# Top-4 neighbour scan writing its results directly, and a new way of carrying run-time semaphore waits

A Trainium2 kernel in raw Bass, reviewed for correctness before it was run.

## The reference

~~~python
import numpy as np
import jax
import jax.numpy as jnp
def _softmax(x, axis=-1):
    return jax.nn.softmax(x, axis=axis)
def _gelu(x):
    return jax.nn.gelu(x, approximate=True)
def _silu(x):
    return jax.nn.silu(x)
def _sigmoid(x):
    return jax.nn.sigmoid(x)
def _layernorm(x, axis=-1, eps=1e-05):
    m = jnp.mean(x, axis=axis, keepdims=True)
    v = jnp.var(x, axis=axis, keepdims=True)
    return (x - m) / jnp.sqrt(v + eps)
def _scatter_add(tgt, idx, src, axis=0):
    return tgt.at[idx].add(src)
def _segment_sum(src, seg, n):
    return jax.ops.segment_sum(src, seg, n)
kernel_name = 'mk_adj_preln_d4_adj_r2_f5057c'
def setup_inputs(seed: int=0):
    np.random.seed(seed)
    _w = jnp.asarray
    def _rec_inputs():
        import jax
        import jax.numpy as jnp
        _gk = jax.random.key(seed)
        x = -0.0005207 + 1.001 * jax.random.normal(jax.random.fold_in(_gk, 1), (4096, 128), jnp.float32)
        _w = (1.0 + jnp.arange(4096, dtype=jnp.float32)) ** (-0.5)
        _w = _w / _w.mean()
        _pij = jnp.clip(0.000976562 * _w[:, None] * _w[None, :], 0.0, 1.0)
        _a = jax.random.uniform(jax.random.fold_in(_gk, 2), (4096, 4096)) < _pij
        _a = jnp.logical_or(_a, jnp.eye(4096, dtype=bool))
        _af = _a.astype(jnp.float32)
        _af = _af * jax.random.uniform(jax.random.fold_in(_gk, 3), (4096, 4096), jnp.float32, 0.05, 1)
        adj = _af
        return (x, adj)
    x, adj = _rec_inputs()
    def _L0_gnn_setup():
        import jax, jax.numpy as jnp
        import numpy as np
        IN_DIM = 128
        OUT_DIM = 128
        N = 8192
        key = jax.random.key(seed)
        k_x, k_adj, k_w, k_b = jax.random.split(key, 4)
        x = jax.random.normal(k_x, (N, IN_DIM), dtype=jnp.float32)
        adj = jax.random.uniform(k_adj, (N, N), dtype=jnp.float32)
        bound = 1.0 / np.sqrt(2 * IN_DIM)
        W = jax.random.uniform(k_w, (OUT_DIM, 2 * IN_DIM), dtype=jnp.float32, minval=-bound, maxval=bound)
        b = jax.random.uniform(k_b, (OUT_DIM,), dtype=jnp.float32, minval=-bound, maxval=bound)
        return {'x': x, 'adj': adj, 'W': W, 'b': b}
    _L0_gnn_all = _L0_gnn_setup()
    _L0_gnn_in = {k: v for k, v in _L0_gnn_all.items() if k in ('W', 'b')}
    del _L0_gnn_all
    def _L1_gnn_setup():
        import jax, jax.numpy as jnp
        import numpy as np
        EPS = 1e-12
        key = jax.random.key(seed)
        k1, k2, k3, k4 = jax.random.split(key, 4)
        N, F_IN, F_OUT = (4096, 128, 128)
        x = jax.random.normal(k1, (N, F_IN), dtype=jnp.float32)
        adj = jax.random.uniform(k2, (N, N), dtype=jnp.float32)
        gain = float(np.sqrt(2.0))
        limit = gain * float(np.sqrt(6.0 / (F_IN + F_OUT)))
        W = jax.random.uniform(k3, (F_OUT, F_IN), dtype=jnp.float32, minval=-limit, maxval=limit)
        b = jax.random.uniform(k4, (F_OUT,), dtype=jnp.float32, minval=-1.0 / np.sqrt(F_IN), maxval=1.0 / np.sqrt(F_IN))
        return {'x': x, 'adj': adj, 'W': W, 'b': b}
    _L1_gnn_all = _L1_gnn_setup()
    _L1_gnn_in = {k: v for k, v in _L1_gnn_all.items() if k in ('W', 'b')}
    del _L1_gnn_all
    def _L2_gnn_setup():
        import jax, jax.numpy as jnp
        import numpy as np
        N, DIM = (8192, 128)
        def _gru_cell(x, h, W_ih, W_hh, b_ih, b_hh):
            gi = x @ W_ih.T + b_ih
            gh = h @ W_hh.T + b_hh
            i_r, i_z, i_n = jnp.split(gi, 3, axis=-1)
            h_r, h_z, h_n = jnp.split(gh, 3, axis=-1)
            r = jax.nn.sigmoid(i_r + h_r)
            z = jax.nn.sigmoid(i_z + h_z)
            n = jnp.tanh(i_n + r * h_n)
            return (1.0 - z) * n + z * h
        key = jax.random.key(seed)
        ks = jax.random.split(key, 8)
        states = jax.random.normal(ks[0], (N, DIM), dtype=jnp.float32)
        adj = jax.random.uniform(ks[1], (N, N), dtype=jnp.float32)
        s = 1.0 / np.sqrt(DIM)
        W_msg = jax.random.uniform(ks[2], (DIM, DIM), minval=-s, maxval=s, dtype=jnp.float32)
        b_msg = jax.random.uniform(ks[3], (DIM,), minval=-s, maxval=s, dtype=jnp.float32)
        W_ih = jax.random.uniform(ks[4], (3 * DIM, DIM), minval=-s, maxval=s, dtype=jnp.float32)
        W_hh = jax.random.uniform(ks[5], (3 * DIM, DIM), minval=-s, maxval=s, dtype=jnp.float32)
        b_ih = jax.random.uniform(ks[6], (3 * DIM,), minval=-s, maxval=s, dtype=jnp.float32)
        b_hh = jax.random.uniform(ks[7], (3 * DIM,), minval=-s, maxval=s, dtype=jnp.float32)
        return {'states': states, 'adj': adj, 'W_msg': W_msg, 'b_msg': b_msg, 'W_ih': W_ih, 'W_hh': W_hh, 'b_ih': b_ih, 'b_hh': b_hh}
    _L2_gnn_all = _L2_gnn_setup()
    _L2_gnn_in = {k: v for k, v in _L2_gnn_all.items() if k in ('W_msg', 'b_msg', 'W_ih', 'W_hh', 'b_ih', 'b_hh')}
    del _L2_gnn_all
    def _L3_gnn_setup():
        import jax, jax.numpy as jnp
        import numpy as np
        def _lap_mul(A, x):
            d = 1.0 / jnp.sqrt(jnp.sum(A, axis=-1))
            return d[:, None] * (A @ (d[:, None] * x))
        key = jax.random.key(seed)
        k1, k2, k3, k4, k5, k6 = jax.random.split(key, 6)
        N, D_IN, D_OUT = (2048, 128, 128)
        x = jax.random.normal(k1, (N, D_IN), dtype=jnp.float32)
        A = jax.random.uniform(k2, (N, N), dtype=jnp.float32)
        s1 = 1.0 / np.sqrt(D_IN)
        W1 = jax.random.uniform(k3, (D_IN, D_OUT), minval=-s1, maxval=s1, dtype=jnp.float32)
        b1 = jax.random.uniform(k4, (D_OUT,), minval=-s1, maxval=s1, dtype=jnp.float32)
        W2 = jax.random.uniform(k5, (D_IN, D_OUT), minval=-s1, maxval=s1, dtype=jnp.float32)
        b2 = jax.random.uniform(k6, (D_OUT,), minval=-s1, maxval=s1, dtype=jnp.float32)
        return {'x': x, 'A': A, 'W1': W1, 'b1': b1, 'W2': W2, 'b2': b2, 'sigma': 1, 'k': 4}
    _L3_gnn_all = _L3_gnn_setup()
    _L3_gnn_in = {k: v for k, v in _L3_gnn_all.items() if k in ('W1', 'b1', 'W2', 'b2')}
    del _L3_gnn_all
    return {'x': x, 'adj': adj, 'L0_gnn_W': _L0_gnn_in['W'], 'L0_gnn_b': _L0_gnn_in['b'], 'L1_gnn_W': _L1_gnn_in['W'], 'L1_gnn_b': _L1_gnn_in['b'], 'L2_gnn_W_msg': _L2_gnn_in['W_msg'], 'L2_gnn_b_msg': _L2_gnn_in['b_msg'], 'L2_gnn_W_ih': _L2_gnn_in['W_ih'], 'L2_gnn_W_hh': _L2_gnn_in['W_hh'], 'L2_gnn_b_ih': _L2_gnn_in['b_ih'], 'L2_gnn_b_hh': _L2_gnn_in['b_hh'], 'L3_gnn_W1': _L3_gnn_in['W1'], 'L3_gnn_b1': _L3_gnn_in['b1'], 'L3_gnn_W2': _L3_gnn_in['W2'], 'L3_gnn_b2': _L3_gnn_in['b2']}
def reference(x, adj, L0_gnn_W, L0_gnn_b, L1_gnn_W, L1_gnn_b, L2_gnn_W_msg, L2_gnn_b_msg, L2_gnn_W_ih, L2_gnn_W_hh, L2_gnn_b_ih, L2_gnn_b_hh, L3_gnn_W1, L3_gnn_b1, L3_gnn_W2, L3_gnn_b2):
    import jax
    import jax.numpy as jnp
    def _L0_gnn_ref(x, adj, W, b):
        import jax, jax.numpy as jnp
        import numpy as np
        IN_DIM = 128
        OUT_DIM = 128
        N = 8192
        h_N = jnp.matmul(adj, x)
        h_cat = jnp.concatenate([x, h_N], axis=-1)
        out = jnp.maximum(jnp.einsum('nd,od->no', h_cat, W) + b, 0.0)
        return out
    def _L1_gnn_ref(x, adj, W, b):
        import jax, jax.numpy as jnp
        import numpy as np
        EPS = 1e-12
        N = adj.shape[0]
        a = adj + jnp.eye(N, dtype=adj.dtype)
        dinv = jax.lax.rsqrt(jnp.sum(a, axis=-1))
        a = a * dinv[:, None] * dinv[None, :]
        h = a @ x
        h = h @ W.T + b
        norm = jnp.linalg.norm(h, axis=1, keepdims=True)
        return h / jnp.maximum(norm, EPS)
    def _L2_gnn_ref(states, adj, W_msg, b_msg, W_ih, W_hh, b_ih, b_hh):
        import jax, jax.numpy as jnp
        import numpy as np
        N, DIM = (8192, 128)
        def _gru_cell(x, h, W_ih, W_hh, b_ih, b_hh):
            gi = x @ W_ih.T + b_ih
            gh = h @ W_hh.T + b_hh
            i_r, i_z, i_n = jnp.split(gi, 3, axis=-1)
            h_r, h_z, h_n = jnp.split(gh, 3, axis=-1)
            r = jax.nn.sigmoid(i_r + h_r)
            z = jax.nn.sigmoid(i_z + h_z)
            n = jnp.tanh(i_n + r * h_n)
            return (1.0 - z) * n + z * h
        agg = adj @ states
        msg = jax.nn.relu(agg @ W_msg.T + b_msg)
        return _gru_cell(msg, states, W_ih, W_hh, b_ih, b_hh)
    def _L3_gnn_ref(x, A, W1, b1, W2, b2, sigma, k):
        import jax, jax.numpy as jnp
        import numpy as np
        def _lap_mul(A, x):
            d = 1.0 / jnp.sqrt(jnp.sum(A, axis=-1))
            return d[:, None] * (A @ (d[:, None] * x))
        z = _lap_mul(A, x) @ W1 + b1
        z = jax.nn.leaky_relu(z, negative_slope=0.1)
        sq = jnp.sum(z * z, axis=-1)
        d2 = sq[:, None] + sq[None, :] - 2.0 * (z @ z.T)
        d2 = jnp.maximum(d2, 0.0)
        S = jnp.sqrt(d2 + 1e-10)
        S = jnp.exp(-S / (2.0 * sigma))
        order = jnp.argsort(-S, axis=-1)
        ranks = jnp.argsort(order, axis=-1)
        S = jnp.where(ranks < k, S, 0.0)
        A2 = S + A
        out = _lap_mul(A2, x) @ W2 + b2
        return out
    h = jnp.maximum(_layernorm(x, axis=-1), 0.0)
    x = x + _L0_gnn_ref(h, adj, L0_gnn_W, L0_gnn_b)
    h = jnp.maximum(_layernorm(x, axis=-1), 0.0)
    x = x + _L1_gnn_ref(h, adj, L1_gnn_W, L1_gnn_b)
    h = jnp.maximum(_layernorm(x, axis=-1), 0.0)
    x = x + _L2_gnn_ref(h, adj, L2_gnn_W_msg, L2_gnn_b_msg, L2_gnn_W_ih, L2_gnn_W_hh, L2_gnn_b_ih, L2_gnn_b_hh)
    h = jnp.maximum(_layernorm(x, axis=-1), 0.0)
    x = x + _L3_gnn_ref(h, adj, L3_gnn_W1, L3_gnn_b1, L3_gnn_W2, L3_gnn_b2, 1, 4)
    return x
_drawn_inputs = setup_inputs
def setup_inputs(seed=0):
    import zlib
    import numpy as np
    out = dict(_drawn_inputs(seed))
    spreads = {}
    factors = {'L1_gnn_b': 7.298,
     'L2_gnn_b_msg': 6.082,
     'L2_gnn_b_ih': 2.765,
     'L2_gnn_b_hh': 4.309,
     'L3_gnn_b1': 2.743}
    for name, (base, spread) in spreads.items():
        noise = np.random.default_rng([zlib.crc32(name.encode()), seed]).standard_normal(out[name].shape)
        drawn = base * np.exp(spread * noise) if base else spread * noise
        out[name] = jnp.asarray(drawn.astype(out[name].dtype))
    for name, factor in factors.items():
        out[name] = (out[name] * factor).astype(out[name].dtype)
    return out
~~~

## The kernel before

This version passed the check below.

~~~python
import concourse.bass as bass
from concourse import mybir
from contextlib import ExitStack
P = 128
N = 4096
BLK = 512
TPB = BLK // P
NB = N // BLK
NT = N // P
LAYERS = 5
SLOTS = 4
STREAMED = NB - 1
TOPK = 4
GSLOTS = 4
(IDENT, W_SELF, W_NEIGH, W_L1, W_MSG, W_IR, W_IZ, W_IN, W_HR, W_HZ, W_HN, W_LAP1, W_LAP2,
 ROW_L1, ROW_LAP1, ROW_LAP2) = range(16)
(C_L0, C_MSG, C_IR, C_IZ, C_IN, C_HR, C_HZ, C_HN) = range(8)
PACK = 16 * P + 8
class Steps:
    def __init__(self, eng, sem):
        self.eng, self.sem, self.base, self.n = eng, sem, 0, 0
    def add(self, ins):
        ins.then_inc(self.sem, 1)
        self.n += 1
    def value(self):
        return self.base + self.n
    def settle(self):
        self.eng.wait_ge(self.sem, self.value())
    def turn(self, base):
        self.base, self.n = base, 0
def streamed(m):
    return (m - 1) % SLOTS, (m - 1) // SLOTS
USES = [sum(1 for m in range(1, NB) if streamed(m)[0] == s) for s in range(SLOTS)]
def loaded_value(q, m):
    s, u = streamed(m)
    return 16 * (USES[s] * q + u + 1)
def previous_use(q, m):
    s, u = streamed(m)
    if u:
        return STREAMED * q + m - SLOTS
    return STREAMED * (q - 1) + 1 + s + SLOTS * (USES[s] - 1)
def gnn_stack(nc, x_in, at_in, pack_in, scaled_rows, out):
    fp32, bf16, u32 = mybir.dt.float32, mybir.dt.bfloat16, mybir.dt.uint32
    ALU, ACT = mybir.AluOpType, mybir.ActivationFunctionType
    ctx = ExitStack()
    with ctx:
        def sb(name, shape, dt=fp32):
            return ctx.enter_context(nc.sbuf_tensor(name, shape, dt))
        def sem(name):
            return ctx.enter_context(nc.semaphore(name))
        X = sb("X", [P, NB, TPB, P])
        G_even = sb("G_even", [P, NB, TPB, P])
        G_odd = sb("G_odd", [P, NB, TPB, P])
        G_last = sb("G_last", [P, NB, TPB, P])
        HT = sb("HT", [P, NB, BLK])
        resident = sb("resident", [P, NB, TPB, BLK])
        ring = sb("ring", [P, SLOTS, TPB, BLK])
        pack = sb("pack", [P, PACK])
        colsum = sb("colsum", [P, TPB, BLK])
        rows_T = sb("rows_T", [P, BLK])
        gate_z = colsum[:, 2, :]
        cand = colsum[:, 3, :]
        nat = sb("nat", [P, TPB, P])
        hn = sb("hn", [P, TPB, P])
        gate_r = hn[:, :, :].rearrange("p t f -> p (t f)")
        hTs = sb("hTs", [P, BLK])
        stats = sb("stats", [P, TPB, 6])
        meanvar = sb("meanvar", [P, TPB, 2])
        std = sb("std", [P, TPB])
        rstd = sb("rstd", [P, TPB])
        degree = sb("degree", [P, NB, TPB])
        deg_pair = sb("deg_pair", [P, 2, TPB])
        deg_root = sb("deg_root", [P, 2, TPB])
        inv_root = sb("inv_root", [P, NB, 2, TPB])
        ssum = sb("ssum", [P, TPB])
        norm = sb("norm", [P, TPB])
        neg_sq = sb("neg_sq", [P, NT])
        sq_aug = colsum[0:3, :, :].bitcast(bf16).rearrange("p t (b n) -> p (t b) n", n=BLK)
        part_hi = sb("part_hi", [3, BLK], bf16)
        part_mid = sb("part_mid", [3, BLK], bf16)
        rest = sb("rest", [3, BLK])
        mixed = sb("mixed", [3, BLK])
        ones3 = sb("ones3", [3, P], bf16)
        halves = sb("halves", [P, 3])
        ones = sb("ones", [P, 1])
        eps_ln = sb("eps_ln", [P, 1])
        eps_d2 = sb("eps_d2", [P, 1])
        gate_bias = sb("gate_bias", [P, 2])
        best = rows_T[:, 0:NT * 8].rearrange("p (t e) -> p t e", e=8)
        best_at = sb("best_at", [P, NT, 8], u32)
        found = sb("found", [P, 2, 8])
        found_at = sb("found_at", [P, 2, 8], u32)
        picks = sb("picks", [P, GSLOTS, TOPK], u32)
        simil = sb("simil", [P, NT, TOPK])
        deg2 = sb("deg2", [P, NT])
        root2 = sb("root2", [P, NT])
        d2inv = sb("d2inv", [P, NT])
        ps = ctx.enter_context(nc.psum_tensor("ps", [P, 8, BLK], fp32))
        TB, GB, AUX = 2, 3, 4
        scores = [G_even, G_odd]
        landing = G_odd[:, :, :, :]
        near = G_even
        w = lambda i: pack[:, i * P:(i + 1) * P]
        col = lambda i: pack[:, 16 * P + i:16 * P + i + 1]
        ident = w(IDENT)
        flat = lambda t, b: t[:, b, :, :].rearrange("p t f -> p (t f)")
        pack_loaded, consts_set = sem("pack_loaded"), sem("consts_set")
        x_loaded = [sem(f"x_loaded{b}") for b in range(NB)]
        res_loaded = sem("res_loaded")
        at_loaded = [sem(f"at_loaded{s}") for s in range(SLOTS)]
        used, summed = sem("used"), sem("summed")
        res_summed = sem("res_summed")
        acc_full, rowsT_ready, nat_full = sem("acc_full"), sem("rowsT_ready"), sem("nat_full")
        stats_ready, std_ready, hn_ready = sem("stats_ready"), sem("std_ready"), sem("hn_ready")
        hT_full, hTs_ready, g_full, g_ready = sem("hT_full"), sem("hTs_ready"), sem("g_full"), sem("g_ready")
        raw_full, raw_ready = sem("raw_full"), sem("raw_ready")
        colsum_ready, degree_full = sem("colsum_ready"), sem("degree_full")
        pair_ready, root_ready, inv_ready = sem("pair_ready"), sem("root_ready"), sem("inv_ready")
        v_ready, ss_ready, ssmax_ready, norm_ready = sem("v_ready"), sem("ss_ready"), sem("ssmax_ready"), sem("norm_ready")
        gates_full, rz_ready, t_ready, n_ready, u_ready = (
            sem("gates_full"), sem("rz_ready"), sem("t_ready"), sem("n_ready"), sem("u_ready"))
        z_ready, zT_full, z2_ready, sqrow_full, aug_ready = (
            sem("z_ready"), sem("zT_full"), sem("z2_ready"), sem("sqrow_full"), sem("aug_ready"))
        ztile_ready, half_full, half_out, scanned = sem("ztile_ready"), sem("half_full"), sem("half_out"), sem("scanned")
        negsq_ready = sem("negsq_ready")
        clamp_ready, dist_ready, simil_ready, deg2_ready, root2_ready = (
            sem("clamp_ready"), sem("dist_ready"), sem("simil_ready"), sem("deg2_ready"), sem("root2_ready"))
        last_ready, rows_stored = sem("last_ready"), sem("rows_stored")
        gathered = [sem(f"gathered{s}") for s in range(GSLOTS)]
        filed = sem("filed")
        picks_ready = sem("picks_ready")
        weighted, x_final, out_stored = sem("weighted"), sem("x_final"), sem("out_stored")
        bias_ready, dve_step, act_step = sem("bias_ready"), sem("dve_step"), sem("act_step")
        carrier = {}
        def hold(eng, semaphore, value):
            eng.wait_ge(semaphore, value)
            if not isinstance(value, int):
                eng.reg_add(carrier[eng.engine], carrier[eng.engine], 1)
        block = ctx.enter_context(nc.Block())
        @block.sync
        def _(sp):
            sp.dma_start(pack[:, :], pack_in).then_inc(pack_loaded, 16)
            for b in range(NB):
                sp.dma_start(X[:, b, :, :], x_in[:, b, :, :]).then_inc(x_loaded[b], 16)
            def load_block(q, first):
                if first:
                    if not isinstance(q, int):
                        sp.wait_ge(res_loaded, q * 16)
                    sp.dma_start(resident[:, q, :, :], at_in[q, 0, :, :, :]).then_inc(res_loaded, 16)
                for m in range(1, NB):
                    s, _u = streamed(m)
                    free = previous_use(q, m)
                    if not isinstance(free, int) or free > 0:
                        sp.wait_ge(used, free)
                        if first:
                            sp.wait_ge(summed, free)
                    sp.dma_start(ring[:, s, :, :], at_in[q % NB, m, :, :, :]).then_inc(at_loaded[s], 16)
            load_block(0, True)
            with sp.Fori(1, NB) as q:
                load_block(q, True)
            sp.wait_ge(summed, STREAMED * NB)
            with sp.Fori(NB, LAYERS * NB) as q:
                load_block(q, False)
        @block.tensor
        def _(pe):
            mm = nc.tensor.matmul
            def main_block(p, b, after):
                q = NB * p + b
                G = (G_even, G_odd, G_even, G_odd, G_last)[p]
                acc = ps[:, b % 2, :]
                if p or not isinstance(b, int):
                    pe.wait_ge(rowsT_ready, q - 1)
                if p == 0:
                    if isinstance(b, int):
                        pe.wait_ge(hTs_ready, 1)
                    mm(acc, w(W_SELF), HT[:, b, :], start=True, stop=False)
                for m in range(NB):
                    if isinstance(b, int):
                        if p < 4:
                            pe.wait_ge(g_ready, NB * p + m + 1)
                        elif m == 0:
                            pe.wait_ge(last_ready, 1)
                    if m == 0:
                        if p == 0:
                            pe.wait_ge(res_loaded, 16 * (b + 1))
                        src = resident[:, b, :, :]
                    else:
                        s, _u = streamed(m)
                        pe.wait_ge(at_loaded[s], loaded_value(q, m))
                        src = ring[:, s, :, :]
                    for k in range(TPB if m else TPB - 1):
                        last = mm(acc, G[:, m, k, :], src[:, k, :],
                                  start=(p > 0 and m == 0 and k == 0), stop=False)
                    if m:
                        last.then_inc(used, 1)
                    if m == NB - 1:
                        mm(acc, G[:, 0, TPB - 1, :], resident[:, b, TPB - 1, :],
                           start=False, stop=True).then_inc(acc_full, 1)
                    if m in after:
                        after[m]()
            def to_natural(p, b):
                q = NB * p + b
                if p == 2:
                    pe.wait_ge(u_ready, b + 1)
                    src = cand
                else:
                    pe.wait_ge(rowsT_ready, q + 1)
                    src = rows_T
                if p == 3 and not (isinstance(b, int) and b == 0):
                    pe.wait_ge(z2_ready, b)
                elif p == 4:
                    if not (isinstance(b, int) and b == 0):
                        pe.wait_ge(x_final, b)
                else:
                    pe.wait_ge(hTs_ready, q + NB)
                for n in range(TPB):
                    last = nc.tensor.transpose(ps[:, TB, n * P:(n + 1) * P], src[:, n * P:(n + 1) * P], ident)
                last.then_inc(nat_full, 1)
            def h_transposes(h):
                pe.wait_ge(hn_ready, h + 1)
                if not (isinstance(h, int) and h == 0):
                    pe.wait_ge(hTs_ready, h)
                for n in range(TPB):
                    last = nc.tensor.transpose(ps[:, TB, n * P:(n + 1) * P], hn[:, n, :], ident)
                last.then_inc(hT_full, 1)
            def operand(h, weight, raw=None):
                pe.wait_ge(hTs_ready, h + 1)
                if not (isinstance(h, int) and h == 0):
                    pe.wait_ge(g_ready, h)
                for n in range(TPB):
                    last = mm(ps[:, GB, n * P:(n + 1) * P], hTs[:, n * P:(n + 1) * P], w(weight),
                              start=True, stop=True)
                last.then_inc(g_full, 1)
                if raw is not None:
                    for n in range(TPB):
                        last = mm(ps[:, AUX, n * P:(n + 1) * P], hTs[:, n * P:(n + 1) * P], w(raw),
                                  start=True, stop=True)
                    last.then_inc(raw_full, 1)
            def degree_sums(b):
                pe.wait_ge(colsum_ready, b + 1)
                if not (isinstance(b, int) and b == 0):
                    pe.wait_ge(pair_ready, b)
                for n in range(TPB):
                    last = mm(ps[:, AUX, n:n + 1], colsum[:, 0, n * P:(n + 1) * P], ones[:, :],
                              start=True, stop=True)
                last.then_inc(degree_full, 1)
            def gates(b):
                pe.wait_ge(rowsT_ready, 2 * NB + b + 1)
                if isinstance(b, int) and b == 0:
                    pe.wait_ge(pair_ready, NB)
                else:
                    pe.wait_ge(raw_ready, b)
                for n, (wi, wh) in enumerate(((W_IR, W_HR), (W_IZ, W_HZ))):
                    mm(ps[:, AUX + n, :], w(wi), rows_T[:, :], start=True, stop=False)
                    mm(ps[:, AUX + n, :], w(wh), HT[:, b, :], start=False, stop=True)
                mm(ps[:, AUX + 2, :], w(W_IN), rows_T[:, :], start=True, stop=True)
                mm(ps[:, AUX + 3, :], w(W_HN), HT[:, b, :], start=True, stop=True).then_inc(gates_full, 1)
            def z_transposes(b):
                pe.wait_ge(z_ready, b + 1)
                for n in range(TPB):
                    last = nc.tensor.transpose(ps[:, TB, n * P:(n + 1) * P], nat[:, n, :], ident)
                last.then_inc(zT_full, 1)
            def square_row(b):
                pe.wait_ge(z2_ready, b + 1)
                if isinstance(b, int) and b == 0:
                    pe.wait_ge(g_ready, 4 * NB)
                else:
                    pe.wait_ge(aug_ready, b)
                mm(ps[0:3, GB, :], halves[:, :], hTs[:, :], start=True, stop=True).then_inc(sqrow_full, 1)
            def epilogue(p, b):
                h = NB * (p + 1) + b
                if p == 0:
                    return {0: lambda: (degree_sums(b), to_natural(p, b)), 3: lambda: h_transposes(h),
                            5: lambda: operand(h, W_L1)}
                if p == 1:
                    return {0: lambda: to_natural(p, b), 4: lambda: h_transposes(h),
                            5: lambda: operand(h, W_MSG)}
                if p == 2:
                    return {0: lambda: gates(b), 2: lambda: to_natural(p, b), 4: lambda: h_transposes(h),
                            5: lambda: operand(h, W_LAP1, W_LAP2)}
                if p == 3:
                    return {0: lambda: to_natural(p, b), 2: lambda: z_transposes(b), 4: lambda: square_row(b)}
                return {0: lambda: to_natural(p, b)}
            def finish(p, b):
                for step in epilogue(p, b).values():
                    step()
            pe.wait_ge(pack_loaded, 16)
            pe.wait_ge(consts_set, 1)
            for b in range(NB):
                h_transposes(b)
                operand(b, W_NEIGH)
            for p in range(4):
                main_block(p, 0, epilogue(p - 1, NB - 1) if p else {})
                with pe.Fori(1, NB) as b:
                    main_block(p, b, epilogue(p, b - 1))
            finish(3, NB - 1)
            pe.wait_ge(aug_ready, NB)
            def pair_rows(t, odd):
                pe.wait_ge(ztile_ready, t + 1)
                zt = (gate_r, hTs)[odd][:, 0:P]
                for half in range(2):
                    if not (isinstance(t, int) and t == 0):
                        pe.wait_ge(half_out, 2 * t + half - 1)
                    for c in range(4 * half, 4 * half + 4):
                        mm(ps[:, c, :], zt, HT[:, c, :], start=True, stop=False)
                        last = mm(ps[:, c, :], ones3[:, :], sq_aug[:, c, :], start=False, stop=True)
                    last.then_inc(half_full, 1)
            pair_rows(0, 0)
            pair_rows(1, 1)
            with pe.Fori(1, NT // 2) as pair:
                t = 2 * pair
                pair_rows(t, 0)
                pair_rows(t + 1, 1)
            pe.wait_ge(half_out, 2 * NT)
            main_block(4, 0, {})
            with pe.Fori(1, NB) as b:
                main_block(4, b, epilogue(4, b - 1))
            finish(4, NB - 1)
        @block.scalar
        def _(act):
            def f(out_ap, in_ap, func, **k):
                return nc.scalar.activation(out_ap, in_ap, func, **k)
            def copy_out(p, b):
                q = NB * p + b
                act.wait_ge(acc_full, q + 1)
                if p or not isinstance(b, int):
                    act.wait_ge(nat_full, q)
                if p == 0:
                    ins = f(rows_T[:, :], ps[:, b % 2, :], ACT.Relu, bias=col(C_L0))
                elif p == 2:
                    ins = f(rows_T[:, :], ps[:, b % 2, :], ACT.Relu, bias=col(C_MSG))
                else:
                    ins = f(rows_T[:, :], ps[:, b % 2, :], ACT.Copy)
                ins.then_inc(rowsT_ready, 1)
            def make_h(h, b, p):
                act.wait_ge(stats_ready, h + 1)
                f(std[:, :], meanvar[:, :, 1], ACT.Sqrt, bias=eps_ln[:, :]).then_inc(std_ready, 1)
                act.wait_ge(hT_full, h + 1)
                if p in (0, 2):
                    f(HT[:, b, :], ps[:, TB, :], ACT.Relu)
                f(hTs[:, :], ps[:, TB, :], ACT.Relu).then_inc(hTs_ready, 1)
                act.wait_ge(g_full, h + 1)
                G = (G_even, G_odd, G_even, G_odd)[p]
                if p in (0, 2):
                    f(flat(G, b), ps[:, GB, :], ACT.Copy).then_inc(g_ready, 1)
                else:
                    if p == 1:
                        hold(act, inv_ready, b + 1)
                    for n in range(TPB):
                        last = f(G[:, b, n, :], ps[:, GB, n * P:(n + 1) * P], ACT.Copy,
                                 scale=inv_root[:, b, 1 if p == 1 else 0, n:n + 1])
                    last.then_inc(g_ready, 1)
                if p == 3:
                    act.wait_ge(raw_full, b + 1)
                    f(flat(G_last, b), ps[:, AUX, :], ACT.Copy).then_inc(raw_ready, 1)
            def epilogue(p, b):
                h = NB * (p + 1) + b
                copy_out(p, b)
                if p == 0:
                    act.wait_ge(pair_ready, b + 1)
                    f(deg_root[:, :, :], deg_pair[:, :, :], ACT.Sqrt).then_inc(root_ready, 1)
                if p == 1:
                    act.wait_ge(v_ready, b + 1)
                    for n in range(TPB):
                        last = f(gate_r[:, n * P:(n + 1) * P], nat[:, n, :], ACT.Square,
                                 accum_out=ssum[:, n:n + 1])
                    last.then_inc(ss_ready, 1)
                    act.wait_ge(ssmax_ready, b + 1)
                    f(norm[:, :], ssum[:, :], ACT.Sqrt).then_inc(norm_ready, 1)
                if p == 2:
                    act.wait_ge(gates_full, b + 1)
                    act.wait_ge(bias_ready, 1)
                    f(gate_r[:, :], ps[:, AUX, :], ACT.Sigmoid, bias=gate_bias[:, 0:1])
                    f(gate_z[:, :], ps[:, AUX + 1, :], ACT.Sigmoid, bias=gate_bias[:, 1:2]).then_inc(rz_ready, 1)
                    act.wait_ge(t_ready, b + 1)
                    f(hTs[:, :], cand[:, :], ACT.Tanh, bias=col(C_IN)).then_inc(n_ready, 1)
                if p == 3:
                    act.wait_ge(z_ready, b + 1)
                    for n in range(TPB):
                        last = f(gate_r[:, n * P:(n + 1) * P], nat[:, n, :], ACT.Square,
                                 accum_out=neg_sq[:, bass.ds(b * TPB + n, 1)])
                    act.wait_ge(zT_full, b + 1)
                    f(HT[:, b, :], ps[:, TB, :], ACT.Copy)
                    f(hTs[:, :], ps[:, TB, :], ACT.Square).then_inc(z2_ready, 1)
                    return
                if p < 3:
                    make_h(h, b, p + 1)
            carrier[act.engine] = act.alloc_register("carrier")
            act.reg_mov(carrier[act.engine], 0)
            act.wait_ge(pack_loaded, 16)
            act.wait_ge(consts_set, 1)
            for b in range(NB):
                make_h(b, b, 0)
            for p in range(4):
                epilogue(p, 0)
                with act.Fori(1, NB) as b:
                    epilogue(p, b)
            act.wait_ge(negsq_ready, 1)
            act.wait_ge(aug_ready, NB)
            def stage_tile(t, odd):
                if isinstance(t, int) and t < 2:
                    act.wait_ge(z2_ready, NB)
                else:
                    act.wait_ge(half_full, 2 * t - 2)
                f((gate_r, hTs)[odd][:, 0:P], HT[:, :, :].rearrange("p b (t n) -> p (b t) n", n=P)[:, t, :],
                  ACT.Copy).then_inc(ztile_ready, 1)
            def pair_out(t, odd):
                if not (isinstance(t, int) and t < 2):
                    act.wait_ge(scanned, t - 1)
                for half in range(2):
                    hold(act, half_full, 2 * t + half + 1)
                    f(scores[odd][:, 4 * half:4 * half + 4, :, :].rearrange("p b t f -> p (b t f)"),
                      ps[:, 4 * half:4 * half + 4, :].rearrange("p c n -> p (c n)"), ACT.Identity,
                      scale=2.0, bias=neg_sq[:, bass.ds(t, 1)]).then_inc(half_out, 1)
            stage_tile(0, 0)
            stage_tile(1, 1)
            def two_tiles(t):
                for odd in range(2):
                    pair_out(t + odd, odd)
                    stage_tile(t + odd + 2, odd)
            two_tiles(0)
            with act.Fori(1, NT // 2 - 1) as pair:
                two_tiles(2 * pair)
            pair_out(NT - 2, 0)
            pair_out(NT - 1, 1)
            act.wait_ge(clamp_ready, 1)
            f(simil[:, :, :], simil[:, :, :], ACT.Sqrt, scale=-1.0, bias=eps_d2[:, :]).then_inc(dist_ready, 1)
            act.wait_ge(dist_ready, 1)
            f(simil[:, :, :], simil[:, :, :], ACT.Exp, scale=-0.5).then_inc(simil_ready, 1)
            act.wait_ge(deg2_ready, 1)
            f(root2[:, :], deg2[:, :], ACT.Sqrt).then_inc(root2_ready, 1)
            def last_block(b):
                copy_out(4, b)
                act.wait_ge(x_final, b + 1)
                act.dma_start(out[b, :, :, :], X[:, b, :, :]).then_inc(out_stored, 16)
            last_block(0)
            with act.Fori(1, NB) as b:
                last_block(b)
            act.wait_ge(out_stored, 16 * NB)
        @block.vector
        def _(dve):
            v = nc.vector
            own = Steps(dve, dve_step)
            def rows_of(t, b):
                return flat(t, b)
            def layernorm(h, b):
                for n in range(TPB):
                    last = v.bn_stats(stats[:, n, :], X[:, b, n, :])
                own.add(last)
                hold(dve, dve_step, own.value())
                for n in range(TPB):
                    last = v.bn_aggr(meanvar[:, n, :], stats[:, n, :])
                last.then_inc(stats_ready, 1)
                dve.wait_ge(std_ready, h + 1)
                own.add(v.reciprocal(rstd[:, :], std[:, :]))
                own.settle()
                if not (isinstance(h, int) and h == 0):
                    dve.wait_ge(hT_full, h)
                for n in range(TPB):
                    last = v.tensor_scalar(hn[:, n, :], X[:, b, n, :], meanvar[:, n, 0:1], rstd[:, n:n + 1],
                                           ALU.subtract, ALU.mult)
                last.then_inc(hn_ready, 1)
            def sum_pieces(b, after):
                if not (isinstance(b, int) and b == 0):
                    dve.wait_ge(degree_full, b)
                dve.wait_ge(res_loaded, 16 * (b + 1))
                last = v.tensor_copy(colsum[:, :, :], resident[:, b, :, :])
                own.add(last)
                for m in range(NB):
                    if m:
                        s, _u = streamed(m)
                        dve.wait_ge(at_loaded[s], loaded_value(b, m))
                        if m == 1:
                            own.settle()
                        else:
                            dve.wait_ge(summed, STREAMED * b + m - 1)
                        v.tensor_tensor(colsum[:, :, :], colsum[:, :, :], ring[:, s, :, :],
                                        ALU.add).then_inc(summed, 1)
                    if m in after:
                        after[m]()
                dve.wait_ge(summed, STREAMED * (b + 1))
                own.add(v.tensor_tensor(colsum[:, 0:2, :], colsum[:, 0:2, :], colsum[:, 2:4, :], ALU.add))
                own.settle()
                v.tensor_tensor(colsum[:, 0, :], colsum[:, 0, :], colsum[:, 1, :],
                                ALU.add).then_inc(colsum_ready, 1)
            def degrees(b):
                dve.wait_ge(degree_full, b + 1)
                if not (isinstance(b, int) and b == 0):
                    dve.wait_ge(root_ready, b)
                v.tensor_copy(degree[:, b, :], ps[:, AUX, 0:TPB])
                v.tensor_copy(deg_pair[:, 0, :], ps[:, AUX, 0:TPB])
                v.tensor_scalar(deg_pair[:, 1, :], ps[:, AUX, 0:TPB], 1.0, None, ALU.add).then_inc(pair_ready, 1)
                dve.wait_ge(root_ready, b + 1)
                v.reciprocal(inv_root[:, b, :, :], deg_root[:, :, :]).then_inc(inv_ready, 1)
            def add_rows(p, b):
                dve.wait_ge(nat_full, NB * p + b + 1)
                own.add(v.tensor_tensor(rows_of(X, b), rows_of(X, b), ps[:, TB, :], ALU.add))
                hold(dve, dve_step, own.value())
            def l1_rows(b):
                q = NB + b
                dve.wait_ge(nat_full, q + 1)
                own.add(v.tensor_tensor(nat[:, :, :].rearrange("p t f -> p (t f)"), rows_of(G_odd, b),
                                        ps[:, TB, :], ALU.add))
                own.settle()
                for n in range(TPB):
                    last = v.scalar_tensor_tensor(nat[:, n, :], nat[:, n, :], inv_root[:, b, 1, n:n + 1],
                                                  w(ROW_L1), ALU.mult, ALU.add)
                last.then_inc(v_ready, 1)
                dve.wait_ge(ss_ready, b + 1)
                v.tensor_scalar(ssum[:, :], ssum[:, :], 1e-24, None, ALU.max).then_inc(ssmax_ready, 1)
                dve.wait_ge(norm_ready, b + 1)
                own.add(v.reciprocal(rstd[:, :], norm[:, :]))
                own.settle()
                for n in range(TPB):
                    last = v.scalar_tensor_tensor(X[:, b, n, :], nat[:, n, :], rstd[:, n:n + 1], X[:, b, n, :],
                                                  ALU.mult, ALU.add)
                own.add(last)
                hold(dve, dve_step, own.value())
            def gru(b):
                dve.wait_ge(rz_ready, b + 1)
                own.add(v.scalar_tensor_tensor(cand[:, :], ps[:, AUX + 3, :], col(C_HN), gate_r[:, :],
                                               ALU.add, ALU.mult))
                own.settle()
                v.tensor_tensor(cand[:, :], cand[:, :], ps[:, AUX + 2, :], ALU.add).then_inc(t_ready, 1)
                dve.wait_ge(n_ready, b + 1)
                own.add(v.tensor_tensor(cand[:, :], HT[:, b, :], hTs[:, :], ALU.subtract))
                own.settle()
                own.add(v.tensor_tensor(cand[:, :], cand[:, :], gate_z[:, :], ALU.mult))
                own.settle()
                v.tensor_tensor(cand[:, :], cand[:, :], hTs[:, :], ALU.add).then_inc(u_ready, 1)
            def lap_rows(b):
                dve.wait_ge(nat_full, 3 * NB + b + 1)
                for n in range(TPB):
                    last = v.scalar_tensor_tensor(nat[:, n, :], ps[:, TB, n * P:(n + 1) * P],
                                                  inv_root[:, b, 0, n:n + 1], w(ROW_LAP1), ALU.mult, ALU.add)
                own.add(last)
                own.settle()
                z = nat[:, :, :].rearrange("p t f -> p (t f)")
                v.scalar_tensor_tensor(z, z, 0.1, z, ALU.mult, ALU.max).then_inc(z_ready, 1)
                dve.wait_ge(sqrow_full, b + 1)
                row = ps[0:3, GB, :]
                own.add(v.tensor_copy(part_hi[:, :], row))
                own.settle()
                own.add(v.tensor_tensor(rest[:, :], row, part_hi[:, :], ALU.subtract))
                own.settle()
                own.add(v.tensor_copy(part_mid[:, :], rest[:, :]))
                own.settle()
                own.add(v.tensor_tensor(rest[:, :], rest[:, :], part_mid[:, :], ALU.subtract))
                own.add(v.tensor_scalar(mixed[:, :], part_hi[:, :], pack[0:3, 0:1], None, ALU.mult))
                own.settle()
                own.add(v.scalar_tensor_tensor(mixed[:, :], part_mid[:, :], pack[0:3, 1:2], mixed[:, :],
                                               ALU.mult, ALU.add))
                own.settle()
                v.scalar_tensor_tensor(sq_aug[:, b, :], rest[:, :], pack[0:3, 2:3], mixed[:, :],
                                       ALU.mult, ALU.add).then_inc(aug_ready, 1)
            def epilogue(p, b):
                h = NB * (p + 1) + b
                if p == 1:
                    l1_rows(b)
                elif p == 2:
                    gru(b)
                    add_rows(p, b)
                elif p == 3:
                    lap_rows(b)
                if p in (1, 2):
                    layernorm(h, b)
            def first_steps(b):
                return {0: lambda: degrees(b), 1: lambda: add_rows(0, b), 2: lambda: layernorm(NB + b, b)}
            carrier[dve.engine] = dve.alloc_register("carrier")
            dve.reg_mov(carrier[dve.engine], 0)
            dve.wait_ge(pack_loaded, 16)
            v.tensor_tensor(gate_bias[:, :], pack[:, 16 * P + C_IR:16 * P + C_IR + 2],
                            pack[:, 16 * P + C_HR:16 * P + C_HR + 2], ALU.add).then_inc(bias_ready, 1)
            for b in range(NB):
                dve.wait_ge(x_loaded[b], 16)
                layernorm(b, b)
            sum_pieces(0, {})
            at, per = own.base + own.n, SUM_STEPS
            with dve.Fori(1, NB) as b:
                own.turn(at + (b - 1) * per)
                sum_pieces(b, first_steps(b - 1))
                assert own.n == per, own.n
            own.turn(at + (NB - 1) * per)
            for step in first_steps(NB - 1).values():
                step()
            for p in range(1, 4):
                epilogue(p, 0)
                at, per = own.base + own.n, EPI_STEPS[p]
                with dve.Fori(1, NB) as b:
                    own.turn(at + (b - 1) * per)
                    epilogue(p, b)
                    assert own.n == per, (p, own.n)
                own.turn(at + (NB - 1) * per)
            dve.wait_ge(z2_ready, NB)
            v.tensor_scalar(neg_sq[:, :], neg_sq[:, :], -1.0, None, ALU.mult).then_inc(negsq_ready, 1)
            def scan(t, odd):
                hold(dve, half_out, 2 * t + 2)
                row = scores[odd][:, :, :, :].rearrange("p b t f -> p (b t f)")
                if not (isinstance(t, int) and t < 2):
                    hold(dve, filed, t - 1)
                own.add(v.max(found[:, odd, :], row))
                hold(dve, dve_step, own.value())
                v.max_index(found_at[:, odd, :], found[:, odd, :], row).then_inc(scanned, 1)
            at = own.base + own.n
            own.turn(at)
            scan(0, 0)
            scan(1, 1)
            with dve.Fori(1, NT // 2) as pair:
                t = 2 * pair
                own.turn(at + t)
                scan(t + 0, 0)
                scan(t + 1, 1)
            own.turn(at + NT)
            dve.wait_ge(filed, NT)
            v.tensor_scalar(simil[:, :, :], best[:, :, 0:TOPK], 0.0, None, ALU.min).then_inc(clamp_ready, 1)
            dve.wait_ge(simil_ready, 1)
            own.add(v.reduce_sum(deg2[:, :], simil[:, :, :], axis=mybir.AxisListType.X))
            own.settle()
            v.tensor_tensor(deg2[:, :], deg2[:, :], degree[:, :, :].rearrange("p b t -> p (b t)"),
                            ALU.add).then_inc(deg2_ready, 1)
            dve.wait_ge(root2_ready, 1)
            own.add(v.reciprocal(d2inv[:, :], root2[:, :]))
            own.settle()
            for t in range(NT):
                last = v.tensor_scalar(G_last[:, t // TPB, t % TPB, :], G_last[:, t // TPB, t % TPB, :],
                                       d2inv[:, t:t + 1], None, ALU.mult)
            last.then_inc(last_ready, 1)
            def weigh(b, k):
                dve.wait_ge(gathered[k], 16 * TOPK * (b + 1))
                slot, dst, t = landing[:, k, :, :], near[:, b, k, :], b * TPB + k
                own.add(v.tensor_scalar(dst, slot[:, 0, :], simil[:, t, 0:1], None, ALU.mult))
                for r in range(1, TOPK):
                    own.settle()
                    ins = v.scalar_tensor_tensor(dst, slot[:, r, :], simil[:, t, r:r + 1], dst,
                                                 ALU.mult, ALU.add)
                    if r < TOPK - 1:
                        own.add(ins)
                ins.then_inc(weighted, 1)
            def last_rows(b):
                for k in range(TPB):
                    weigh(b, k)
                dve.wait_ge(weighted, TPB * b + TPB)
                dve.wait_ge(nat_full, 4 * NB + b + 1)
                own.add(v.tensor_tensor(nat[:, :, :].rearrange("p t f -> p (t f)"), rows_of(near, b),
                                        ps[:, TB, :], ALU.add))
                own.settle()
                for n in range(TPB):
                    last = v.scalar_tensor_tensor(nat[:, n, :], nat[:, n, :],
                                                  d2inv[:, bass.ds(b * TPB + n, 1)],
                                                  w(ROW_LAP2), ALU.mult, ALU.add)
                own.add(last)
                own.settle()
                v.tensor_tensor(rows_of(X, b), rows_of(X, b), nat[:, :, :].rearrange("p t f -> p (t f)"),
                                ALU.add).then_inc(x_final, 1)
            last_rows(0)
            at, per = own.base + own.n, LAST_STEPS
            with dve.Fori(1, NB) as b:
                own.turn(at + (b - 1) * per)
                last_rows(b)
                assert own.n == per, own.n
        @block.gpsimd
        def _(pool):
            g = nc.gpsimd
            carrier[pool.engine] = pool.alloc_register("carrier")
            pool.reg_mov(carrier[pool.engine], 0)
            g.memset(ones3[:, :], 1.0)
            g.memset(halves[:, :], -0.5)
            g.memset(ones[:, :], 1.0)
            g.memset(eps_ln[:, :], 1e-5)
            g.memset(eps_d2[:, :], 1e-10).then_inc(consts_set, 1)
            def file_tile(t, odd):
                pool.wait_ge(scanned, t + 1)
                g.tensor_copy(best[:, t, :], found[:, odd, :])
                g.tensor_copy(best_at[:, t, :], found_at[:, odd, :]).then_inc(filed, 1)
            with pool.Fori(0, NT // 2) as pair:
                file_tile(2 * pair, 0)
                file_tile(2 * pair + 1, 1)
            pool.wait_ge(last_ready, 1)
            pool.dma_start(scaled_rows.rearrange("(b t p) f -> p (b t) f", t=TPB, p=P),
                           G_last.rearrange("p b t f -> p (b t) f")).then_inc(rows_stored, 16)
            pool.wait_ge(rows_stored, 16)
            def gather(t, k):
                if not (isinstance(t, int) and t < GSLOTS):
                    pool.wait_ge(weighted, t - GSLOTS + 1)
                g.tensor_copy(picks[:, k, :], best_at[:, t, 0:TOPK]).then_inc(picks_ready, 1)
                hold(pool, picks_ready, t + 1)
                for r in range(TOPK):
                    pool.indirect_dma_start(
                        out=landing[:, k, r, :], out_offset=None, in_=scaled_rows,
                        in_offset=bass.IndirectOffsetOnAxis(ap=picks[:, k, r:r + 1], axis=0),
                    ).then_inc(gathered[k], 16)
            for k in range(GSLOTS):
                gather(k, k)
            with pool.Fori(1, NT // GSLOTS) as turn:
                for k in range(GSLOTS):
                    gather(GSLOTS * turn + k, k)
SUM_STEPS = 5
EPI_STEPS = {1: 5, 2: 6, 3: 7}
LAST_STEPS = 14
def kernel(**inputs):
    import numpy as np
    import concourse.bacc as bacc
    from concourse.bass_utils import run_bass_kernel_spmd
    fp32 = mybir.dt.float32
    get = lambda n: np.asarray(inputs[n])
    x = np.ascontiguousarray(get("x").reshape(NB, TPB, P, P).transpose(2, 0, 1, 3))
    at = np.ascontiguousarray(get("adj").reshape(NB, BLK, NB, TPB, P).transpose(0, 2, 4, 3, 1))
    w0, w1, wm = get("L0_gnn_W"), get("L1_gnn_W"), get("L2_gnn_W_msg")
    wi, wh = get("L2_gnn_W_ih"), get("L2_gnn_W_hh")
    bi, bh = get("L2_gnn_b_ih").reshape(3, P), get("L2_gnn_b_hh").reshape(3, P)
    mats = [np.eye(P, dtype=np.float32), w0[:, :P].T, w0[:, P:].T, w1.T, wm.T]
    mats += [wi[g * P:(g + 1) * P].T for g in range(3)] + [wh[g * P:(g + 1) * P].T for g in range(3)]
    mats += [get("L3_gnn_W1"), get("L3_gnn_W2")]
    mats += [np.broadcast_to(get(n), (P, P)) for n in ("L1_gnn_b", "L3_gnn_b1", "L3_gnn_b2")]
    cols = [get("L0_gnn_b"), get("L2_gnn_b_msg"), bi[0], bi[1], bi[2], bh[0], bh[1], bh[2]]
    pack = np.ascontiguousarray(np.concatenate(mats + [c.reshape(P, 1) for c in cols], axis=1))
    nc = bacc.Bacc("TRN2", target_bir_lowering=False, num_devices=1, dynamic_dma_scratch_size=8192)
    arrays = {"x_rows": x, "adj_t": at, "packed": pack}
    aps = [nc.dram_tensor(n, a.shape, fp32, kind="ExternalInput").ap() for n, a in arrays.items()]
    scaled_rows = nc.dram_tensor("scaled_rows", (N, P), fp32, kind="Internal").ap()
    out = nc.dram_tensor("out_rows", (NB, P, TPB, P), fp32, kind="ExternalOutput").ap()
    gnn_stack(nc, *aps, scaled_rows, out)
    r = run_bass_kernel_spmd(nc, [arrays], core_ids=[0])
    got = r.results[0]["out_rows"]
    return np.ascontiguousarray(got.transpose(0, 2, 1, 3)).reshape(N, P)
~~~

## The change

The neighbour scan is unrolled over its 32 tiles, so VectorE can write each tile's top eight values and indices straight into `best` and `best_at`. The two-slot `found` buffers, the GpSimd filing loop and the `filed` semaphore are then no longer needed. Where a wait still depends on a loop register, `hold` follows it with a one-column operation on the same engine into a small `spare` tile, in place of a counter register. Everything after the scan keeps its order and its step counts.

~~~diff
--- before.py
+++ after.py
@@ -87,10 +87,8 @@
         eps_d2 = sb("eps_d2", [P, 1])
         gate_bias = sb("gate_bias", [P, 2])
         best = rows_T[:, 0:NT * 8].rearrange("p (t e) -> p t e", e=8)
         best_at = sb("best_at", [P, NT, 8], u32)
-        found = sb("found", [P, 2, 8])
-        found_at = sb("found_at", [P, 2, 8], u32)
         picks = sb("picks", [P, GSLOTS, TOPK], u32)
         simil = sb("simil", [P, NT, TOPK])
         deg2 = sb("deg2", [P, NT])
         root2 = sb("root2", [P, NT])
@@ -126,17 +124,22 @@
         clamp_ready, dist_ready, simil_ready, deg2_ready, root2_ready = (
             sem("clamp_ready"), sem("dist_ready"), sem("simil_ready"), sem("deg2_ready"), sem("root2_ready"))
         last_ready, rows_stored = sem("last_ready"), sem("rows_stored")
         gathered = [sem(f"gathered{s}") for s in range(GSLOTS)]
-        filed = sem("filed")
         picks_ready = sem("picks_ready")
         weighted, x_final, out_stored = sem("weighted"), sem("x_final"), sem("out_stored")
         bias_ready, dve_step, act_step = sem("bias_ready"), sem("dve_step"), sem("act_step")
-        carrier = {}
+        spare = sb("spare", [P, 4])
         def hold(eng, semaphore, value):
             eng.wait_ge(semaphore, value)
-            if not isinstance(value, int):
-                eng.reg_add(carrier[eng.engine], carrier[eng.engine], 1)
+            if isinstance(value, int):
+                return
+            if eng is nc.vector:
+                nc.vector.memset(spare[:, 0:1], 0.0)
+            elif eng is nc.scalar:
+                nc.scalar.activation(spare[:, 1:2], ones[:, :], ACT.Copy)
+            else:
+                nc.gpsimd.tensor_tensor(spare[:, 2:3], ones[:, :], ones[:, :], ALU.add)
         block = ctx.enter_context(nc.Block())
         @block.sync
         def _(sp):
             sp.dma_start(pack[:, :], pack_in).then_inc(pack_loaded, 16)
@@ -384,10 +387,8 @@
                     f(hTs[:, :], ps[:, TB, :], ACT.Square).then_inc(z2_ready, 1)
                     return
                 if p < 3:
                     make_h(h, b, p + 1)
-            carrier[act.engine] = act.alloc_register("carrier")
-            act.reg_mov(carrier[act.engine], 0)
             act.wait_ge(pack_loaded, 16)
             act.wait_ge(consts_set, 1)
             for b in range(NB):
                 make_h(b, b, 0)
@@ -565,10 +566,8 @@
                 if p in (1, 2):
                     layernorm(h, b)
             def first_steps(b):
                 return {0: lambda: degrees(b), 1: lambda: add_rows(0, b), 2: lambda: layernorm(NB + b, b)}
-            carrier[dve.engine] = dve.alloc_register("carrier")
-            dve.reg_mov(carrier[dve.engine], 0)
             dve.wait_ge(pack_loaded, 16)
             v.tensor_tensor(gate_bias[:, :], pack[:, 16 * P + C_IR:16 * P + C_IR + 2],
                             pack[:, 16 * P + C_HR:16 * P + C_HR + 2], ALU.add).then_inc(bias_ready, 1)
             for b in range(NB):
@@ -593,26 +592,16 @@
                 own.turn(at + (NB - 1) * per)
             dve.wait_ge(z2_ready, NB)
             v.tensor_scalar(neg_sq[:, :], neg_sq[:, :], -1.0, None, ALU.mult).then_inc(negsq_ready, 1)
             def scan(t, odd):
-                hold(dve, half_out, 2 * t + 2)
+                dve.wait_ge(half_out, 2 * t + 2)
                 row = scores[odd][:, :, :, :].rearrange("p b t f -> p (b t f)")
-                if not (isinstance(t, int) and t < 2):
-                    hold(dve, filed, t - 1)
-                own.add(v.max(found[:, odd, :], row))
-                hold(dve, dve_step, own.value())
-                v.max_index(found_at[:, odd, :], found[:, odd, :], row).then_inc(scanned, 1)
-            at = own.base + own.n
-            own.turn(at)
-            scan(0, 0)
-            scan(1, 1)
-            with dve.Fori(1, NT // 2) as pair:
-                t = 2 * pair
-                own.turn(at + t)
-                scan(t + 0, 0)
-                scan(t + 1, 1)
-            own.turn(at + NT)
-            dve.wait_ge(filed, NT)
+                own.add(v.max(best[:, t, :], row))
+                own.settle()
+                v.max_index(best_at[:, t, :], best[:, t, :], row).then_inc(scanned, 1)
+            for t in range(NT):
+                scan(t, t % 2)
+            dve.wait_ge(scanned, NT)
             v.tensor_scalar(simil[:, :, :], best[:, :, 0:TOPK], 0.0, None, ALU.min).then_inc(clamp_ready, 1)
             dve.wait_ge(simil_ready, 1)
             own.add(v.reduce_sum(deg2[:, :], simil[:, :, :], axis=mybir.AxisListType.X))
             own.settle()
@@ -660,22 +649,13 @@
                 assert own.n == per, own.n
         @block.gpsimd
         def _(pool):
             g = nc.gpsimd
-            carrier[pool.engine] = pool.alloc_register("carrier")
-            pool.reg_mov(carrier[pool.engine], 0)
             g.memset(ones3[:, :], 1.0)
             g.memset(halves[:, :], -0.5)
             g.memset(ones[:, :], 1.0)
             g.memset(eps_ln[:, :], 1e-5)
             g.memset(eps_d2[:, :], 1e-10).then_inc(consts_set, 1)
-            def file_tile(t, odd):
-                pool.wait_ge(scanned, t + 1)
-                g.tensor_copy(best[:, t, :], found[:, odd, :])
-                g.tensor_copy(best_at[:, t, :], found_at[:, odd, :]).then_inc(filed, 1)
-            with pool.Fori(0, NT // 2) as pair:
-                file_tile(2 * pair, 0)
-                file_tile(2 * pair + 1, 1)
             pool.wait_ge(last_ready, 1)
             pool.dma_start(scaled_rows.rearrange("(b t p) f -> p (b t) f", t=TPB, p=P),
                            G_last.rearrange("p b t f -> p (b t) f")).then_inc(rows_stored, 16)
             pool.wait_ge(rows_stored, 16)
~~~

## The check

The check is the build for the chip, then a run in the instruction-level simulator with its race detector on. The run must end, and the outputs must be finite and agree with the reference within bounds. The ways it can end:

A. it passes
B. a data race: two accesses to the same memory (SBUF, PSUM or DRAM) that nothing orders, a PSUM bank conflict among them
C. a semaphore race: a wait that different increments can meet, or an increment or clear that is not ordered with a wait and can change what the wait sees
D. deadlock or hang: instructions wait on each other for ever, whether the build finds the cycle, the simulator stops, or the run times out
E. NaN or inf turns up in an output or on the way
F. wrong values: finite, but they differ from the reference by more than the check allows
G. a read of memory that was never written or still holds another tile's data, or an access out of bounds
H. the build refuses the kernel: no space, an operand or instruction that the hardware rules do not allow, or a check of the builder such as low-precision accumulation
I. the chip stops the program with an error

## The review, before the run

**Scan results.** `best` is a view of `rows_T[:, 0:256]`. Its earlier reader is PE's `to_natural(3, 7)`. VectorE first writes it after `dve.wait_ge(half_out, 2 * t + 2)`. That needs ACT's output, which needs `half_full`, and PE raises `half_full` only after `finish(3, NB - 1)`. The next writer is ACT's `copy_out(4, 0)`, which follows `act.wait_ge(clamp_ready, 1)`. Safe.

**max to max_index.** `own.add(v.max(best[:, t, :], row))`, then `own.settle()`, then the read. All values are Python integers, since the phase-3 loop ends with an integer `own.turn(...)`. 32 tiles add 32 steps to `own.n`, the amount `own.turn(at + NT)` used to restore, so later settles stay correct. No `EPI_STEPS` or `LAST_STEPS` figure moves, because `hold` adds no steps.

**best_at.** GpSimd reads it in `gather` after `pool.wait_ge(last_ready, 1)`. VectorE raises `last_ready` after `dve.wait_ge(scanned, NT)`. Safe without `filed`.

**Score buffers.** ACT refills `scores[odd]` for tile t after `scanned >= t - 1`, so tile t-2 has been fully scanned. `scanned` reaches 32 and `half_out` 64, matching their final waits. No cycle: tiles 0 and 1 need no `scanned`, and PE half h of tile t needs `ztile_ready >= t + 1`, which ACT raises after tile t-2's output, and `half_out >= 2t + h - 1`.

**Later reuse.** `G_odd` becomes `landing` after `last_ready`. VectorE writes `near` (`G_even`) after its own scans, with `scanned` waited. Safe.

**Shapes and space.** `v.max` and `v.max_index` write eight columns of fp32 and u32, as before. `spare` adds 16 bytes per partition while `found` and `found_at` free 128. Values and indices no longer pass through a copy, so the numerics are unchanged.

**Uninitialised reads.** `spare` is never read. ACT reads `ones` after `consts_set`. GpSimd reads it after `last_ready`, which already depends on `consts_set` through ACT and VectorE.

**Filler on VectorE.** Each memset of `spare[:, 0:1]` is followed by a later VectorE instruction whose increment is waited for before the next memset: `dve_step` after `bn_stats`, or `std_ready` after `bn_aggr`. Ordered.

**Filler on GpSimd.** The wait on `picks_ready` covers a copy issued after the previous filler. The filler must still stand between that wait and the indirect DMA. It does so if the DMA follows it in the Pool queue.

**Filler on ACT: least trust.** In `make_h` the `g_full` wait orders one trip after the last. In `pair_out`, tiles 2 to 29 issue two fillers each into `spare[:, 1:2]`. Take t = 2:
- The second filler waits for `half_full >= 6`.
- PE's second half of tile 2 waited only for `half_out >= 4`, which is tile 1's output.
- No semaphore therefore proves that the first filler has completed.

Only ACT's program order separates these two writes. They store the same value, nothing reads it, and a 2048-element activation lies between them. The Trainium skill's PSUM page calls the ScalarE queue strict FIFO, and its VectorE page shows same-engine read-after-write, not write-after-write, as the measured hazard. A detector that demands a semaphore for every same-engine overlap would report this. The unchanged code gives no ACT precedent either way, though PE accumulates repeatedly into one bank on program order.

**Build.** `eng is nc.vector` relies on the block handing over the same object. If it did not, VectorE and ACT holds would emit GpSimd work in the wrong place. The kernel already mixes `dve` with `nc.vector`, which makes identity likely. The fillers must also accept register-valued waits.

A 0.51, B 0.29, C 0.02, D 0.03, E 0.01, F 0.02, G 0.03, H 0.08, I 0.01

Forecast: A

## The result

The version failed with a data race.

~~~text
RaceCondition: Single-core race (core 0)
WRITE(spare) without proper synchronization with prior op WRITE(spare) which is Activation instruction #336, but this WRITE is only synchronized with Activation instructions through #334.
Prior Instruction I-1811 : ACT Activation wait:S[half_full]>=R[Activation_tmp_1808] out=[dt.float32@spare_set+1:[[4, 128], [1, 1]]] in=[dt.float32@ones_set:[[1, 128], [1, 1]], 0, 1, 0] func=ActivationFunctionType.Copy 
Current Instruction I-1820 : ACT Activation wait:S[half_full]>=R[Activation_tmp_1817] out=[dt.float32@spare_set+1:[[4, 128], [1, 1]]] in=[dt.float32@ones_set:[[1, 128], [1, 1]], 0, 1, 0] func=ActivationFunctionType.Copy 
~~~

## The repair

A later version passed the same check. Against the failing version:

~~~diff
--- before.py
+++ after.py
@@ -128,17 +128,21 @@
         picks_ready = sem("picks_ready")
         weighted, x_final, out_stored = sem("weighted"), sem("x_final"), sem("out_stored")
         bias_ready, dve_step, act_step = sem("bias_ready"), sem("dve_step"), sem("act_step")
-        spare = sb("spare", [P, 4])
+        SPARES = 8
+        spare = sb("spare", [P, 3 * SPARES])
+        holds = [0]
         def hold(eng, semaphore, value):
             eng.wait_ge(semaphore, value)
             if isinstance(value, int):
                 return
+            holds[0] += 1
+            at = lambda e: spare[:, e * SPARES + holds[0] % SPARES:e * SPARES + holds[0] % SPARES + 1]
             if eng is nc.vector:
-                nc.vector.memset(spare[:, 0:1], 0.0)
+                nc.vector.memset(at(0), 0.0)
             elif eng is nc.scalar:
-                nc.scalar.activation(spare[:, 1:2], ones[:, :], ACT.Copy)
+                nc.scalar.activation(at(1), ones[:, :], ACT.Copy)
             else:
-                nc.gpsimd.tensor_tensor(spare[:, 2:3], ones[:, :], ones[:, :], ALU.add)
+                nc.gpsimd.tensor_tensor(at(2), ones[:, :], ones[:, :], ALU.add)
         block = ctx.enter_context(nc.Block())
         @block.sync
         def _(sp):
~~~

## Which parts matter

Each of these was run through the same check:

- only the part of the repair at lines 131 to 131 (from `spare = sb("spare", [P, 4])`) of the failing version: failed with a data race, as before

## Why

**The fault.** A register-valued wait made through `hold` now has a filler write behind it. On ScalarE that is:

`nc.scalar.activation(spare[:, 1:2], ones[:, :], ACT.Copy)`

Every such filler on this engine writes the same column, `spare[:, 1:2]`. In the passing version the instruction after the wait was `eng.reg_add(...)`, which touches no SBUF, so there was nothing to overlap.

**Finding the two writes.** The activations that ScalarE executes can be counted:

- The first loop of `make_h` issues 4 × 8 = 32.
- Epilogue 0 issues 8 for block 0 and 9 for each of the other seven, filler included: 71.
- Epilogues 1, 2 and 3 issue 80, 88 and 56. The running total is 327.
- `stage_tile` twice gives 328 and 329.
- `two_tiles(0)` uses integer values, so it has no fillers. Tile 0's scores are 330 and 331, the staging of tile 2 is 332, tile 1's scores are 333 and 334, and the staging of tile 3 is 335.
- The first loop trip begins with tile 2's first filler, 336. Its first score is 337 and its second filler is 338.

The tool's "Activation instruction #336" is therefore tile 2's first filler, and the current write is tile 2's second.

**Why only through #334.** The second filler waits for `half_full` to reach 2·2 + 1 + 1 = 6. PE raises the sixth increment after `pe.wait_ge(half_out, 2 * t + half - 1)`, which is 4 for tile 2, half 1. The fourth `half_out` is tile 1's second score, #334. Nothing in that chain shows that #336 has finished, which is what the message says.

The same gap recurs. For any tile t in the loop, the second filler is ordered only through tile t-1's last score, which stands before tile t's first filler. The first filler of tile t+1 is ordered only through tile t's first score, before tile t's second filler.

**The repair.** `holds[0] += 1` and `at(...)` give each traced hold its own column out of eight per engine. The ScalarE loop body traces four holds, so its four fillers get four different columns. A column comes round again only on the next trip, two tiles later:

- A first filler of tile t+2 is ordered through tile t+1's first score.
- A second filler of tile t+2 is ordered through tile t+1's second score.

Both points lie after tile t's fillers. So the unordered overlap is removed from the program, not hidden from the detector. By the same counting two alternating columns would be enough in this loop (not run).

**Which lines matter.** The run with only the part at line 131 still raced: a wider `spare` changes nothing while every ScalarE filler writes column 1. The repair needs the column choice in the ScalarE branch, together with the counter and the space it uses. The VectorE and GpSimd branches look unnecessary by count, because each of their fillers waits on an instruction issued after the previous one. No run separates them, and the failing run stopped too early to test the GpSimd fillers. The direct writes to `best` and `best_at` have no part in this message, and the repaired version keeps them.

## On a chip

The outputs would very probably be unharmed: both fillers store the same copied 1.0, and no line reads `spare`, so the order of the two writes cannot show. This rests on the code, with the Trainium skill's PSUM page adding that the ScalarE queue is strict FIFO; no chip run is shown.

## The review in hindsight

The review named the cause and then chose another letter. It worked out the very pair the tool reports: tile 2, `half_full >= 6`, `half_out >= 4`, and "No semaphore therefore proves that the first filler has completed." It also said that a detector demanding a semaphore for same-engine overlap would report this. It still gave A 0.51 and B 0.29.

The step that went wrong is the discount that followed: equal values, no reader, a FIFO queue. The first two bear on harm, while the check asks whether anything orders two accesses, and the detector did not take the queue's order as ordering this pair.

The sentence "The unchanged code gives no ACT precedent either way" is too broad, since a near precedent exists. ScalarE rewrites `simil` in place twice, and the kernel puts `act.wait_ge(dist_ready, 1)` between the Sqrt and the Exp, although the same engine issues both. That case has a read as well as a write, so it is not a pure write-after-write. It still shows that program order on ScalarE was not relied on for the overlapping bytes there. The `summed` and `own.settle()` waits on VectorE point the same way.

The PE accumulation offered as a counterweight concerns matmuls into PSUM and says little about ScalarE writes to SBUF. The worry over the engine identity test did not come up for ScalarE: the message shows its filler issued as an ACT Activation.

## What to carry to other kernels

When a change adds a dummy instruction that writes memory, treat its target as a real buffer and find the wait or explicit drain that orders each write after the previous one to the same bytes, on the same engine too (PE's matmuls of one row tile among themselves apart). Identical values and a missing reader bear on harm, but this race detector reported the pair all the same. Scratch that is rotated over several columns helps only if the writing instructions select different columns, and if the wait before a column's reuse covers its last write; enlarging the tile alone still failed here.
